# A change to a kernel

A Trainium2 kernel in Tile. Each change is traced through the code before it is run; then its result is given, and at the end why.

## The inputs

From the reference program:

~~~python
kernel_name = 'mk_adj_resnorm_d2_adj_128_ddecc1'
def setup_inputs(seed: int = 0):
    np.random.seed(seed)
    _w = jnp.asarray
    def _rec_inputs():
        import jax
        import jax.numpy as jnp
        _gk = jax.random.key(seed)
        x = -0.0005207 + 1.001 * jax.random.normal(jax.random.fold_in(_gk, 1), (3327, 128), jnp.float32)
        _a = jax.random.bernoulli(jax.random.fold_in(_gk, 2), 0.00120228, (3327, 3327))
        _a = jnp.logical_or(_a, jnp.eye(3327, dtype=bool))
        _af = _a.astype(jnp.float32)
        _af = _af * jax.random.uniform(jax.random.fold_in(_gk, 3), (3327, 3327), jnp.float32, 0.05, 1)
        adj = _af
        return x, adj
    x, adj = _rec_inputs()
    def _L0_gnn_setup():
        import jax, jax.numpy as jnp
        import numpy as np
        N = 16384
        IN_DIM = 128
        OUT_DIM = 128
        def _message(X, A, W):
            deg = jnp.sum(A, axis=1, keepdims=True)
            A_norm = A / jnp.where(deg > 0, deg, 1.0)
            return A_norm @ X @ W
        key = jax.random.key(seed)
        k1, k2, k3, k4 = jax.random.split(key, 4)
        X = jax.random.normal(k1, (N, IN_DIM), dtype=jnp.float32)
        A = jax.random.uniform(k2, (N, N), dtype=jnp.float32)
        W_in = jax.random.normal(k3, (IN_DIM, OUT_DIM), dtype=jnp.float32) / np.sqrt(IN_DIM)
        W_out = jax.random.normal(k4, (IN_DIM, OUT_DIM), dtype=jnp.float32) / np.sqrt(IN_DIM)
        return {'X': X, 'A': A, 'W_in': W_in, 'W_out': W_out}
    _L0_gnn_all = _L0_gnn_setup()
    _L0_gnn_in = {k: v for k, v in _L0_gnn_all.items() if k in ('W_in', 'W_out', )}
    del _L0_gnn_all
    def _L1_gnn_setup():
        import jax, jax.numpy as jnp
        import numpy as np
        N = 1024
        D = 128
        H = 8
        key = jax.random.key(seed)
        ks = jax.random.split(key, 7)
        s = (D * H) ** (-0.5)
        return {'x': jax.random.normal(ks[0], (N, D), dtype=jnp.float32), 'spatial_encoding': jax.random.normal(ks[1], (N, N), dtype=jnp.float32), 'edge_encoding': jax.random.normal(ks[2], (N, N), dtype=jnp.float32), 'Wq': jax.random.normal(ks[3], (D * H, D), dtype=jnp.float32) * s, 'Wk': jax.random.normal(ks[4], (D * H, D), dtype=jnp.float32) * s, 'Wv': jax.random.normal(ks[5], (D * H, D), dtype=jnp.float32) * s, 'Wo': jax.random.normal(ks[6], (D, D * H), dtype=jnp.float32) * s}
    _L1_gnn_all = _L1_gnn_setup()
    _L1_gnn_in = {k: v for k, v in _L1_gnn_all.items() if k in ('Wq', 'Wk', 'Wv', 'Wo', )}
    del _L1_gnn_all
    return {
        "x": x,
        "adj": adj,
        "L0_gnn_W_in": _L0_gnn_in["W_in"],
        "L0_gnn_W_out": _L0_gnn_in["W_out"],
        "L1_gnn_Wq": _L1_gnn_in["Wq"],
        "L1_gnn_Wk": _L1_gnn_in["Wk"],
        "L1_gnn_Wv": _L1_gnn_in["Wv"],
        "L1_gnn_Wo": _L1_gnn_in["Wo"],
    }
~~~

## The kernel

This version passes the check below. Parts that the changes do not touch are left out, as marked.

~~~python
from contextlib import ExitStack
import concourse.bass as bass
import concourse.tile as tile
from concourse import mybir
from concourse._compat import with_exitstack
from concourse.bass import ds
from concourse.masks import make_identity
F32 = mybir.dt.float32
BF16 = mybir.dt.bfloat16
U32 = mybir.dt.uint32
I32 = mybir.dt.int32
AF = mybir.ActivationFunctionType
ALU = mybir.AluOpType
AX = mybir.AxisListType
ENG = mybir.EngineType
PSUM = bass.MemoryType.PSUM
DRAM = bass.MemoryType.DRAM
P = 128
N = 3327
NT = 26
NP = NT * P
D = 128
H = 8
HEADS = D
G = NP * D
NB = 512
BLOCKS = [(n0, min(NB, N - n0)) for n0 in range(0, N, NB)]
GH = 4
NG = HEADS // GH
PARTS = 3
QROWS = [0, 0, 0, 1, 1, 2]
KROWS = [(0, 3), (3, 2), (5, 1)]
KR = 8 * len(QROWS)
VW = H + 1
CW = 10
SLOTS = 16
EPS = 1e-5
LOWEST = -3.0e38
MW = 1024
THIRD = N // 3
QUARTER = 32
STRIPE = 26
PACE = 4
LEAD = 38
TURN = 8
MIXED = (0, 2)
PAIRED = MW
SLOTS_MX = 5
def paired_from(head):
    return -head * N % (2 * D)
def bank_cuts(width):
    return [(c, min(NB, width - c)) for c in range(0, width, NB)]
@with_exitstack
def gnn_layers(ctx: ExitStack, tc: tile.TileContext, x, adj, adjt, w_in, w_out, wq, wk, wv, wo, out):
    nc = tc.nc
    const = ctx.enter_context(tc.tile_pool(name="const", bufs=1))
    dram = ctx.enter_context(tc.tile_pool(name="dram", bufs=1, space=DRAM))
    ident = const.tile([P, P], F32, name="ident")
    make_identity(nc, ident)
    eps = const.tile([P, 1], F32, name="eps")
    nc.vector.memset(eps, EPS)
    x1 = const.tile([P, NT, D], F32, name="x1")
    near = const.tile([P, NT, SLOTS], U32, name="near")
    weight = const.tile([P, NT, SLOTS], F32, name="weight")
    gain = const.tile([P, NT, SLOTS], F32, name="gain")
    bad = const.tile([1, 1], I32, name="bad")
    q_d = dram.tile([PARTS * H, G + N], BF16, name="q_d")
    k_d = dram.tile([PARTS * H, G], BF16, name="k_d")
    kk_d = dram.tile([2 * PARTS * H, G // 2], BF16, name="kk_d")
    v_d = dram.tile([G, VW], F32, name="v_d")
    qf_d = dram.tile([G, H], F32, name="qf_d")
    kf_d = dram.tile([G, H], F32, name="kf_d")
    kn_d = dram.tile([N, HEADS * H], F32, name="kn_d")
    vn_d = dram.tile([N, HEADS * H], F32, name="vn_d")
    ones_d = dram.tile([2, NP], BF16, name="ones_d")
    negmax_d = dram.tile([NG * len(BLOCKS), 2, GH * NB], BF16, name="negmax_d")
    flatmax_d = dram.tile([2, G], BF16, name="flatmax_d")
    o_d = dram.tile([H + 1, G], F32, name="o_d")
    near_d = dram.tile([G, CW], F32, name="near_d")
    def norm_stats(rows, stats, small):
        st = small.tile([P, nc.vector.BN_STATS_DIM], F32, name="st")
        nc.vector.bn_stats(st, rows)
        nc.vector.bn_aggr(stats, st)
    def apply_norm(rows, stats, small, dst):
        nt = rows.shape[1]
        std = small.tile([P, nt], F32, name="std")
        nc.scalar.activation(std, stats[:, :, 1], AF.Sqrt, bias=eps)
        rstd = small.tile([P, nt], F32, name="rstd")
        nc.vector.reciprocal(rstd, std)
        for t in range(nt):
            nc.vector.tensor_scalar(
                dst(t), rows[:, t, :], stats[:, t, 0:1], rstd[:, t : t + 1], op0=ALU.subtract, op1=ALU.mult
            )
    c_att = ExitStack()
    with ExitStack() as c0:
        keep = c0.enter_context(tc.tile_pool(name="keep", bufs=1, side="right"))
        x1t = keep.tile([P, NP], F32, name="x1t")
        ws = {name: keep.tile([P, H * D], F32, name=name) for name in ("wq", "wk", "wv")}
        with ExitStack() as c1:
            first = c1.enter_context(tc.tile_pool(name="first", bufs=1))
            x0 = first.tile([P, NT, D], F32, name="x0")
            nc.sync.dma_start(x0, x.rearrange("(t p) d -> p t d", p=P))
            for name in ("w_in", "w_out"):
                ws[name] = first.tile([P, D], F32, name=name)
            for name, w in (("w_in", w_in), ("w_out", w_out), ("wq", wq), ("wk", wk), ("wv", wv)):
                nc.gpsimd.dma_start(ws[name], w)
            ones = first.tile([2, NP], BF16, name="ones")
# ... lines 108 to 110 left out
            zeros = first.tile([1, G - HEADS * N, CW], F32, name="zeros")
# ... lines 112 to 117 left out
            big = c1.enter_context(tc.tile_pool(name="big", bufs=1))
            rows = c1.enter_context(tc.tile_pool(name="rows", bufs=6))
            small = c1.enter_context(tc.tile_pool(name="small", bufs=2))
            unread = big.tile([P, N], BF16, name="unread")
            count = big.tile([P, NT], F32, name="count")
            below = big.tile([P, NT], F32, name="below")
            top_w = big.tile([P, NT, 3 * 8], F32, name="top_w")
            top_at = big.tile([P, NT, 3 * 8], U32, name="top_at")
            slot = big.tile([P, NT, SLOTS], U32, name="slot")
            recip, yt = {}, {}
            degs = {}
            for name in ("in", "out"):
                degs[name] = big.tile([P, NT], F32, name=f"deg_{name}")
                recip[name] = big.tile([P, NT], F32, name=f"recip_{name}")
            pos = big.tile([P, NT], F32, name="pos")
            def inverse(name, ts):
                deg, r = degs[name][:, ts], recip[name][:, ts]
                nc.vector.scalar_tensor_tensor(pos[:, ts], deg, 0.0, deg, op0=ALU.is_gt, op1=ALU.mult)
                nc.vector.scalar_tensor_tensor(r, deg, 0.0, pos[:, ts], op0=ALU.is_le, op1=ALU.add)
                nc.vector.reciprocal(r, r)
            def mixed(name, t, ps):
                mix = ps.tile([P, D], F32, name="mix")
                nc.tensor.matmul(mix, yt[name][:, t * P : (t + 1) * P], ws[f"w_{name}"], start=True, stop=True)
                nc.vector.scalar_tensor_tensor(
                    x0[:, t, :], mix, recip[name][:, t : t + 1], x0[:, t, :], op0=ALU.mult, op1=ALU.add
                )
            with tc.tile_pool(name="ps_acc", bufs=1, space=PSUM) as ps_acc:
                for name, a, other in (("out", adj, "in"), ("in", adjt, "out")):
                    acc = ps_acc.tile([P, len(BLOCKS), NB], F32, name="acc")
                    deg = degs[other]
                    for t in range(NT):
                        a_t = rows.tile([P, N], F32, name="a_t")
                        (nc.sync, nc.scalar)[t % 2].dma_start(a_t, a[t * P : (t + 1) * P, :])
                        nc.scalar.activation(unread, a_t, AF.Copy, accum_out=deg[:, t : t + 1])
                        for b, (n0, w) in enumerate(BLOCKS):
                            nc.tensor.matmul(acc[:, b, :w], x0[:, t, :], a_t[:, n0 : n0 + w], start=t == 0, stop=t == NT - 1)
                        if name == "in":
                            nc.vector.tensor_reduce(below[:, t : t + 1], a_t, axis=AX.X, op=ALU.min)
                            inverse("out", slice(t, t + 1))
                            mixed("out", t, ps_acc)
                            continue
                        nc.scalar.activation(unread, a_t, AF.Sign, accum_out=count[:, t : t + 1])
                        for c in range(3):
                            part = a_t[:, c * THIRD : (c + 1) * THIRD]
                            nc.vector.max(top_w[:, t, 8 * c : 8 * c + 8], part)
                            nc.vector.max_index(top_at[:, t, 8 * c : 8 * c + 8], top_w[:, t, 8 * c : 8 * c + 8], part)
                        nc.vector.max(weight[:, t, :8], top_w[:, t, :])
                        nc.vector.max_index(slot[:, t, :8], weight[:, t, :8], top_w[:, t, :])
                        rest = small.tile([P, 3 * 8], F32, name="rest")
                        nc.vector.match_replace(rest, weight[:, t, :8], top_w[:, t, :], 0.0)
                        nc.vector.max(weight[:, t, 8:], rest)
                        nc.vector.max_index(slot[:, t, 8:], weight[:, t, 8:], rest)
                    yt[name] = big.tile([P, NP], F32, name=f"yt_{name}")
# ... lines 171 to 175 left out
            where = big.tile([P, NT, SLOTS], F32, name="where")
            slot_f = big.tile([P, NT, SLOTS], F32, name="slot_f")
            nc.vector.tensor_copy(slot_f, slot)
            at_f = big.tile([P, NT, 3 * 8], F32, name="at_f")
            nc.vector.tensor_copy(at_f, top_at)
            for c in range(1, 3):
                nc.vector.tensor_scalar(at_f[:, :, 8 * c : 8 * c + 8], at_f[:, :, 8 * c : 8 * c + 8], float(c * THIRD), None, op0=ALU.add)
            place = big.tile([P, 3 * 8], F32, name="place")
            for c in range(3 * 8):
                nc.gpsimd.memset(place[:, c : c + 1], float(c))
            for t0 in range(0, NT, 2):
                these = slice(t0, t0 + 2)
                shape = [P, 2, SLOTS, 3 * 8]
                hit = small.tile(shape, F32, name="hit")
# ... lines 190 to 195 left out
                nc.vector.tensor_mul(hit, hit, at_f[:, these, None, :].to_broadcast(shape))
                nc.vector.tensor_reduce(where[:, these, :], hit, axis=AX.X, op=ALU.add)
            nc.vector.tensor_scalar(where, where, float(N - 1), None, op0=ALU.min)
            nc.vector.tensor_copy(near, where)
            with tc.tile_pool(name="ps_mix", bufs=2, space=PSUM) as ps_mix:
                stats = big.tile([P, NT, 2], F32, name="stats")
# ... lines 202 to 205 left out
                for t0 in range(0, NT, 4):
                    tr = ps_mix.tile([P, 4, P], F32, name="tr")
# ... lines 208 to 211 left out
                over = small.tile([P, NT], F32, name="over")
                used = small.tile([P, NT, SLOTS], F32, name="used")
                nc.vector.tensor_scalar(used, weight, 0.0, None, op0=ALU.is_gt)
                nc.vector.tensor_reduce(over, used, axis=AX.X, op=ALU.add)
                nc.vector.tensor_tensor(over, over, count, op=ALU.not_equal)
                nc.vector.tensor_scalar(below, below, -1.0, 0.0, op0=ALU.mult, op1=ALU.max)
                nc.vector.tensor_add(over, over, below)
                nc.vector.tensor_tensor(used[:, :, 1:], where[:, :, 1:], where[:, :, : SLOTS - 1], op=ALU.is_equal)
                nc.vector.tensor_mul(used[:, :, 1:], used[:, :, 1:], weight[:, :, 1:])
                twice = small.tile([P, NT], F32, name="twice")
                nc.vector.tensor_reduce(twice, used[:, :, 1:], axis=AX.X, op=ALU.max)
                nc.vector.tensor_add(over, over, twice)
                most = small.tile([P, 1], F32, name="most")
                nc.vector.reduce_max(most, over, axis=AX.X)
                mark = small.tile([P, 1], F32, name="mark")
                nc.vector.tensor_scalar(mark, most, 0.0, None, op0=ALU.is_gt)
                ones = small.tile([P, 1], F32, name="ones")
                nc.vector.memset(ones, 1.0)
                marks = ps_mix.tile([1, 1], F32, name="marks", bufs=1)
                nc.tensor.matmul(marks, mark, ones, start=True, stop=True)
                nc.vector.tensor_copy(bad, marks)
        early = c_att.enter_context(tc.tile_pool(name="early", bufs=1))
        load = c_att.enter_context(tc.tile_pool(name="load", bufs=2))
        q_pool = []
        coming = {}
        def load_group(g):
            k = k_st[g % 2]
            v4 = load.tile([P, GH, NT, VW], F32, name="v4")
            heads = k_d[:, g * GH * N : g * GH * N + GH * N]
            pairs = []
            for slot, parts in KROWS:
                src = heads[: H * parts].rearrange("r (j n) -> r j n", j=GH)
                pairs.append((k[H * slot : H * slot + H * parts, :, :N], src))
                rows = slice(64 + H * slot, 64 + H * slot + H * parts)
                for j in range(GH):
                    if j not in MIXED:
                        pairs.append((k[rows, j, :N], src[:, j]))
                        continue
                    n0 = paired_from(g * GH + j)
                    at = ((g * GH + j) * N + n0) // 2
                    for s in range(2):
                        pairs.append(
                            (
                                k[rows, j, s * PAIRED // 2 : (s + 1) * PAIRED // 2],
                                kk_d.rearrange("(a d h) x -> d a h x", a=PARTS, d=2)[s, :parts, :, at : at + PAIRED // 2],
                            )
                        )
                    if n0:
                        pairs.append((k[rows, j, PAIRED : PAIRED + n0], src[:, j, :n0]))
                    pairs.append((k[rows, j, PAIRED + n0 : N], src[:, j, PAIRED + n0 :]))
            for j in range(GH):
                at = (g * GH + j) * N
                pairs.append((v4[:, j, :, :], v_d[at : at + NP, :].rearrange("(t p) w -> p t w", p=P)))
            coming[g] = pairs
            return k, v4
        def load_queries(g, b):
            n0, w = BLOCKS[b]
            wp = -(-w // P) * P
            q = q_pool[0].tile([P, GH, NB], BF16, name="q_st")
            at = g * GH * N + n0
            pairs = coming[g, b] = []
            for base in (0, 64):
                for slot, part in enumerate(QROWS):
                    r = base + H * slot
                    src = q_d[part * H : (part + 1) * H, at : at + GH * N].rearrange("h (j n) -> h j n", j=GH)
                    pairs.append((q[r : r + H, :, :wp], src[:, :, :wp]))
            return q
        groups, queries = {}, {}
        def group_of(g):
            if g not in groups:
                groups[g] = load_group(g)
            return groups[g]
        def queries_of(g, b):
            if (g, b) not in queries:
                queries[g, b] = load_queries(g, b)
            return queries[g, b]
        def begin(what):
            nc.sync.dma_start(*coming[what].pop(0))
            if not coming[what]:
                del coming[what]
        def begin_all(what):
            while what in coming:
                begin(what)
        def begin_next():
            if coming:
                begin(min(coming, key=lambda what: not isinstance(what, tuple)))
        k_st = [early.tile([P, GH, NP], BF16, name="k_st0")]
        for j in range(GH):
            nc.sync.dma_start(k_st[0][KR : KR + 2, j, :], ones_d)
        with ExitStack() as c1:
            stage = c1.enter_context(tc.tile_pool(name="stage", bufs=2, side="right"))
            vbuf = c1.enter_context(tc.tile_pool(name="vbuf", bufs=1, side="right"))
            ps_pr = c1.enter_context(tc.tile_pool(name="ps_pr", bufs=4, space=PSUM))
            v_sb = [vbuf.tile([P, D, VW], F32, name=f"v_sb{i}") for i in range(2)]
            for v in v_sb:
                nc.gpsimd.memset(v, 1.0)
            def mixed_keys(s, full, sb):
                pairs = full.rearrange("p h (c a) -> p h c a", a=2)
                both = stage.tile([P, 2, H, D // 2], F32, name="both")
                nc.gpsimd.tensor_add(both[:, 0], pairs[:, :, :, 0], pairs[:, :, :, 1])
                nc.gpsimd.tensor_sub(both[:, 1], pairs[:, :, :, 0], pairs[:, :, :, 1])
                left = stage.tile([P, 2, H, D // 2], F32, name="left", bufs=3)
                nc.scalar.mul(sb[:, 0, :, :, s], both, 0.5)
                nc.vector.scalar_tensor_tensor(left, both, 0.5, sb[:, 0, :, :, s], op0=ALU.mult, op1=ALU.subtract)
                nc.scalar.copy(sb[:, 1, :, :, s], left)
                nc.vector.tensor_sub(sb[:, 2, :, :, s], left, sb[:, 1, :, :, s])
            def store_mixed(t, sb):
                for head in range(HEADS):
                    if head % GH not in MIXED:
                        continue
                    first = (head * N + paired_from(head)) // (2 * D)
                    p0, p1 = max(first, t * P), min(first + PAIRED // (2 * D), (t + 1) * P)
                    while p0 < p1:
                        n = 1 << (p1 - p0).bit_length() - 1
                        nc.sync.dma_start(
                            kk_d[:, p0 * D : (p0 + n) * D].rearrange("r (p c) -> p r c", p=n),
                            sb[p0 - t * P : p0 - t * P + n].rearrange("p a d h s c -> p (a d h) (s c)"),
                        )
                        p0 += n
            for t in range(NT // 2):
                g = slice(2 * t * P * D, 2 * (t + 1) * P * D)
                parts_of = {}
                for name in ("wq", "wk"):
                    parts_of[name] = stage.tile([P, PARTS, H, 2, D], BF16, name="parts", bufs=3)
                both_sb = stage.tile([P, PARTS, 2, H, 2, D // 2], BF16, name="both_sb")
                for s in range(2):
                    for name in ("wq", "wk", "wv"):
                        pr = ps_pr.tile([P, H * D], F32, name="pr")
                        rows = x1t[:, 2 * t * P : 2 * (t + 1) * P].rearrange("d (p s) -> d s p", s=2)[:, s]
                        for c, w in bank_cuts(H * D):
                            nc.tensor.matmul(pr[:, c : c + w], rows, ws[name][:, c : c + w], start=True, stop=True)
                        if name == "wv":
                            v = v_sb[s]
# ... lines 345 to 347 left out
                        full = stage.tile([P, H, D], F32, name="full", bufs=4)
                        nc.scalar.mul(full.rearrange("p h c -> p (h c)"), pr, 0.5 * D**-0.5 if name == "wq" else 1.0)
                        flat = stage.tile([P, D, H], F32, name="flat", bufs=3)
                        if name == "wq":
                            nc.gpsimd.tensor_copy(flat, full.rearrange("p h c -> p c h"))
                        else:
                            nc.scalar.copy(flat, pr.rearrange("p (h c) -> p c h", h=H))
                        nc.gpsimd.dma_start(
                            (qf_d if name == "wq" else kf_d)[g, :].rearrange("(p s c) h -> p s c h", p=P, s=2)[:, s], flat
                        )
                        if name == "wk":
# ... lines 359 to 362 left out
                        left = stage.tile([P, H, D], F32, name="left", bufs=3)
# ... lines 364 to 367 left out
                        if s:
                            nc.sync.dma_start(
                                (q_d if name == "wq" else k_d)[:, g].rearrange("r (p c) -> p r c", p=P),
                                sb.rearrange("p a h s c -> p (a h) (s c)"),
                            )
                group_of(0)
                for _ in range(4 if t else 0):
                    begin_next()
            nc.scalar.activation(gain, weight, AF.Exp, scale=-2.0)
            nc.vector.tensor_scalar(gain, gain, -1.0, 1.0, op0=ALU.mult, op1=ALU.add)
    with c_att as c1:
        fixed = c1.enter_context(tc.tile_pool(name="fixed", bufs=1))
        q_pool.append(c1.enter_context(tc.tile_pool(name="q_pool", bufs=5)))
        work = c1.enter_context(tc.tile_pool(name="work", bufs=2))
        probs = c1.enter_context(tc.tile_pool(name="probs", bufs=16))
        side = c1.enter_context(tc.tile_pool(name="side", bufs=1))
        ps_e = c1.enter_context(tc.tile_pool(name="ps_e", bufs=3, space=PSUM))
        ps_m = c1.enter_context(tc.tile_pool(name="ps_m", bufs=2, space=PSUM))
        ps_o = c1.enter_context(tc.tile_pool(name="ps_o", bufs=1, space=PSUM))
        k_st.append(fixed.tile([P, GH, NP], BF16, name="k_st1"))
        for j in range(GH):
            nc.sync.dma_start(k_st[1][KR : KR + 2, j, :], ones_d)
        mxs = [fixed.tile([P, NB // P, GH, SLOTS_MX], F32, name=f"mx{i}") for i in range(2)]
        for mx in mxs:
            nc.vector.memset(mx, LOWEST)
        def items_of(mx, i):
            plain = {
                j: [([(j, c)], [(j, c + NB)], "all", [mx[:, i, j, c // MW : c // MW + 1]]) for c in range(0, 3 * MW, MW)]
                for j in range(GH)
            }
            for n, j in enumerate(MIXED):
                at = lambda slot: mx[:, i, j, slot : slot + 1]
                yield [(j, PAIRED // 2)], [(j, PAIRED)], "size", [at(1)]
                yield [(j, 0)], [(j, PAIRED + NB)], "sums", [at(0), at(3)]
                yield plain[j][2]
                yield from plain[j + 1]
            yield [(0, 3 * MW), (1, 3 * MW)], [(2, 3 * MW), (3, 3 * MW)], "tails", [mx[:, i, :, SLOTS_MX - 1]]
        def maxima():
            for g in range(NG):
                for b, (n0, w) in enumerate(BLOCKS):
                    ntl = -(-w // P)
                    k, _ = group_of(g)
                    q = queries_of(g, b)
# ... lines 411 to 417 left out
                    for i in range(ntl):
                        for n, item in enumerate(items_of(mx, i)):
                            turn()
                            if n % 2 or ntl < NB // P:
                                begin_next()
                            yield (k, q, i, *item)
                    late.append([1, lowest, (g, b, q, mx)])
            for _ in range(TURN + 4):
                turn()
                yield None
        late = []
        def turn():
            for entry in late:
                entry[0] -= 1
            while late and late[0][0] < 0:
                _, part, args = late.pop(0)
                part(*args)
        def lowest(g, b, q, mx):
            ntl = -(-BLOCKS[b][1] // P)
            nm = work.tile([P, GH, NB // P], F32, name="nm")
            nc.vector.tensor_reduce(
                nm[:, :, :ntl], mx[:, :ntl].rearrange("p i j c -> p j i c"), axis=AX.X, op=ALU.max, negate=True
            )
            two = work.tile([P, 2, GH, NB // P], BF16, name="two")
            if ntl < NB // P:
                nc.gpsimd.memset(two, 0.0)
            nc.gpsimd.tensor_copy(two[:, 0, :, :ntl], nm[:, :, :ntl])
            nc.gpsimd.tensor_sub(two[:, 1, :, :ntl], nm[:, :, :ntl], two[:, 0, :, :ntl])
            late.append([TURN, to_queries, (g, b, q, two)])
        def to_queries(g, b, q, two):
            n0, w = BLOCKS[b]
            turned = work.tile([P, 32], BF16, name="turned")
# ... lines 450 to 460 left out
            )
        sizes = []
        def max_item(item):
            k, q, i, *banks, kind, dst = item
            m = ps_m.tile([P, MW], F32, name="m")
            tail = N - 3 * MW
            for n, bank in enumerate(banks):
                width = NB if len(bank) == 1 else tail
                for x, (j, c0) in enumerate(bank):
                    at = n * NB + x * NB // 2
                    nc.tensor.matmul(
                        m[:, at : at + width],
                        q[64 : 64 + KR, j, i * P : (i + 1) * P],
                        k[64 : 64 + KR, j, c0 : c0 + width],
                        start=True,
                        stop=True,
                    )
                yield
            if kind == "size":
                sizes.append(work.tile([P, NB], F32, name="size"))
                taken = nc.scalar.activation(sizes[-1], m[:, :NB], AF.Abs)
            yield
            if kind == "sums":
                larger = work.tile([P, NB], F32, name="larger")
                nc.vector.tensor_tensor_reduce(
                    larger, sizes.pop(0), m[:, :NB], scale=1.0, scalar=LOWEST, op0=ALU.add, op1=ALU.max, accum_out=dst[0]
                )
            src = m if kind == "all" else m[:, NB:]
            if kind == "tails":
                src = m.rearrange("p (n c) -> p n c", n=GH)[:, :, :tail]
            reduced = nc.vector.tensor_reduce(dst[-1], src, axis=AX.X, op=ALU.max)
            if kind == "size":
                tc.declare_no_dep(reduced.ins, taken.ins, reason="they read two banks of one tile")
            yield
        def by_node():
            for n0 in range(0, N, STRIPE):
                n = min(STRIPE, N - n0)
                for flat, table in ((kf_d, kn_d), (v_d[:, :H], vn_d)):
                    nc.sync.dma_start(
                        table[n0 : n0 + n, :].rearrange("n (d h) -> d n h", h=H),
                        flat[: HEADS * N, :].rearrange("(d n) h -> d n h", n=N)[:, n0 : n0 + n, :],
                    )
                    yield
        def neighbours():
            wanted = [(table, t, i) for t in range(NT) for table in (kn_d, vn_d) for i in range(SLOTS)]
            gathered = []
            def gather():
                while wanted and len(gathered) < 3:
                    table, t, i = wanted.pop(0)
                    rows = side.tile([P, HEADS, H], F32, name="near_rows", bufs=4)
                    nc.gpsimd.indirect_dma_start(
                        rows.rearrange("p d h -> p (d h)"), None, table, bass.IndirectOffsetOnAxis(ap=near[:, t, i : i + 1], axis=0)
                    )
                    gathered.append(rows)
                return gathered.pop(0)
            pieces = []
            def cuts(t):
                last = min(P, N - t * P)
                whole = [(p0, QUARTER) for p0 in range(0, P, QUARTER)]
                return whole if last == P else [*whole[:-1], (96, 16), (112, last - 112)]
            def load(t):
                qn = side.tile([P, HEADS, H], F32, name="qn", bufs=2)
                nodes = qf_d[: HEADS * N, :].rearrange("(d n) h -> n d h", n=N)
                if len(cuts(t)) > P // QUARTER:
                    nc.gpsimd.memset(qn, 0.0)
                for p0, n in cuts(t):
                    pieces.append((qn[p0 : p0 + n], nodes[t * P + p0 : t * P + p0 + n]))
                return qn
            def store(t, acc):
                nodes = near_d[: HEADS * N, :].rearrange("(d n) w -> n d w", n=N)
                for p0, n in cuts(t):
                    pieces.append((nodes[t * P + p0 : t * P + p0 + n], acc[p0 : p0 + n]))
            def transfer():
                if pieces:
                    nc.sync.dma_start(*pieces.pop(0))
            qn = load(0)
            while pieces:
                transfer()
            stored = None
            for t in range(NT):
                s = side.tile([P, SLOTS, HEADS], F32, name="s")
                for i in range(SLOTS):
                    kg = gather()
                    prod = side.tile([P, HEADS, H], F32, name="prod", bufs=2)
                    nc.gpsimd.tensor_mul(prod, qn, kg)
                    half = side.tile([P, HEADS, H // 2], F32, name="half")
                    nc.gpsimd.tensor_add(half, prod[:, :, :4], prod[:, :, 4:])
                    quarter = side.tile([P, HEADS, H // 4], F32, name="quarter")
                    nc.gpsimd.tensor_add(quarter, half[:, :, :2], half[:, :, 2:])
                    nc.gpsimd.tensor_add(s[:, i, :], quarter[:, :, 0], quarter[:, :, 1])
                    nc.gpsimd.tensor_scalar(s[:, i, :], s[:, i, :], weight[:, t, i : i + 1], 1.0, op0=ALU.add, op1=ALU.mult)
                    if i == SLOTS // 2 and stored:
                        store(*stored)
                    transfer()
                    yield
                yield
                acc = side.tile([P, HEADS, CW], F32, name="acc", bufs=2)
                top = side.tile([P, HEADS], F32, name="top")
                m8 = side.tile([P, SLOTS // 2, HEADS], F32, name="prod", bufs=2)
                for i in (0, 4):
                    nc.vector.tensor_max(m8[:, i : i + 4], s[:, i : i + 4], s[:, 8 + i : 12 + i])
                    yield
                nc.vector.tensor_max(m8[:, :4], m8[:, :4], m8[:, 4:])
                yield
                nc.vector.tensor_max(m8[:, :2], m8[:, :2], m8[:, 2:4])
                nc.vector.tensor_max(top, m8[:, 0], m8[:, 1])
                yield
                nc.gpsimd.tensor_copy(acc[:, :, CW - 1], top)
                nc.gpsimd.tensor_sub(s, s, top[:, None, :].to_broadcast([P, SLOTS, HEADS]))
                yield
                for i in range(0, SLOTS, 4):
                    yield
                    nc.scalar.activation(s[:, i : i + 4], s[:, i : i + 4], AF.Exp, scale=2.0)
                nc.gpsimd.tensor_mul(s, s, gain[:, t, :, None].to_broadcast([P, SLOTS, HEADS]))
                sums = side.tile([P, SLOTS // 2, HEADS], F32, name="prod", bufs=2)
                nc.gpsimd.tensor_add(sums, s[:, : SLOTS // 2, :], s[:, SLOTS // 2 :, :])
                nc.gpsimd.tensor_add(sums[:, :4], sums[:, :4], sums[:, 4:])
                nc.gpsimd.tensor_add(sums[:, :2], sums[:, :2], sums[:, 2:4])
                nc.gpsimd.tensor_add(acc[:, :, H], sums[:, 0], sums[:, 1])
                if t + 1 < NT:
                    qn = load(t + 1)
                yield
                for i in range(SLOTS):
                    vg = gather()
# ... lines 585 to 587 left out
                    else:
                        prod = side.tile([P, HEADS, H], F32, name="prod", bufs=2)
                        nc.gpsimd.tensor_mul(prod, vg, share)
                        nc.gpsimd.tensor_add(acc[:, :, :H], acc[:, :, :H], prod)
                    transfer()
                    yield
                stored = (t, acc)
            store(*stored)
            while pieces:
                transfer()
                yield
        stream = maxima()
        beside = (x for stage in (by_node(), neighbours()) for x in stage)
        with tc.manual_schedule(engines={ENG.PE, ENG.Activation, ENG.DVE, ENG.Pool, ENG.SP}):
            def next_item():
                item = next(stream, None)
                return max_item(item) if item is not None else iter(())
            for _ in range(2 * LEAD):
                for _ in next_item():
                    pass
            o = ps_o.tile([P, NB], F32, name="o")
            nc.vector.memset(o, 0.0)
            waiting = []
            def products(now, half):
                if not waiting or waiting[0][0] > now - 2:
                    return
                _, (g, v4, t, pt, e, n0), parts = waiting[0]
                if t == 0 and half == 0:
                    return
                c, w = parts.pop(0)
                for j in range(GH):
                    nc.tensor.matmul(
# ... lines 620 to 625 left out
                if t == NT - 1:
                    o_sb = work.tile([P, NB], F32, name="o_sb")
                    nc.scalar.copy(o_sb[:, :w], o[:, :w])
                    for j in range(GH):
                        at = (g * GH + j) * N + n0
                        nc.sync.dma_start(o_d[:, at : at + w], o_sb[32 * j : 32 * j + H + 1, :w])
                if not parts:
                    waiting.pop(0)
            total = 0
            for g in range(NG):
                for b, (n0, w) in enumerate(BLOCKS):
                    k, v4 = group_of(g)
                    q = queries_of(g, b)
                    per = 1 if w == NB else 2
                    for t in range(NT):
                        pt = P if t < NT - 1 else P - (NP - N)
                        e = []
                        for j0 in range(0, GH, 2 * per):
                            m = next_item()
                            banks = []
                            for y in range(2):
                                next(m, None)
                                bank = ps_e.tile([P, per, NB // per], F32, name="e_ps")
                                for j in range(per):
# ... lines 650 to 655 left out
                                    )
                                banks.append(bank)
                            for bank in banks:
                                es = probs.tile([P, per, NB // per], F32, name="es")
                                nc.scalar.activation(es[:pt, :, :w], bank[:pt, :, :w], AF.Exp, scale=2.0)
                                e += [es[:, j, :] for j in range(per)]
                                next(m, None)
# ... lines 663 to 665 left out
                        if per == 2:
                            products(total, 1)
                        size = NB // 2 if 0 < t < NT - 1 else NB
                        waiting.append((total, (g, v4, t, pt, e, n0), [(c, min(size, w - c)) for c in range(0, w, size)]))
                        total += 1
                        if total % PACE == 0:
# ... lines 672 to 676 left out
    def last(c1, quotients):
        keep = c1.enter_context(tc.tile_pool(name="keep3", bufs=1))
        load = c1.enter_context(tc.tile_pool(name="load3", bufs=3))
        small = c1.enter_context(tc.tile_pool(name="small3", bufs=2))
        ps_t = c1.enter_context(tc.tile_pool(name="ps_t3", bufs=2, space=PSUM))
        ps_y = c1.enter_context(tc.tile_pool(name="ps_y", bufs=2, space=PSUM))
        wo_sb = keep.tile([P, H, D], F32, name="wo_sb")
        nc.scalar.dma_start(wo_sb, wo)
        x2 = keep.tile([P, NT, D], F32, name="x2")
        nc.vector.memset(x2[:, NT - 1, :], 0.0)
        stats = keep.tile([P, NT, 2], F32, name="stats3")
        for t in range(NT):
            pt = P if t < NT - 1 else P - (NP - N)
            o_t = load.tile([P, H + 1, D], F32, name="o_t")
            nc.sync.dma_start(o_t, o_d[:, t * P * D : (t + 1) * P * D].rearrange("h (p c) -> p h c", c=D))
            quotients(load, small, t, pt, o_t)
            tr = ps_t.tile([P, H, P], F32, name="tr")
            for h in range(H):
                nc.tensor.transpose(tr[:, h, :pt], o_t[:pt, h, :], ident[:pt, :pt])
            ot = load.tile([P, H, P], F32, name="ot")
            nc.scalar.copy(ot[:, :, :pt], tr[:, :, :pt])
            y = ps_y.tile([P, D], F32, name="y")
# ... lines 699 to 702 left out
        y_sb = keep.tile([P, NT, D], F32, name="y_sb")
# ... lines 704 to 708 left out
    def divide(small, pt, o_t):
        rs = small.tile([P, D], F32, name="rs")
        nc.vector.reciprocal(rs[:pt], o_t[:pt, H, :])
        nc.vector.tensor_mul(o_t[:pt, :H, :], o_t[:pt, :H, :], rs[:pt, None, :].to_broadcast([pt, H, D]))
    def joined(load, small, t, pt, o_t):
        g = slice(t * P * D, (t + 1) * P * D)
        c_t = load.tile([P, 2, D], BF16, name="c_t")
        nc.sync.dma_start(c_t, flatmax_d[:, g].rearrange("a (p c) -> p a c", c=D))
        n_t = load.tile([P, D, CW], F32, name="n_t")
        nc.sync.dma_start(n_t, near_d[g, :].rearrange("(p c) w -> p c w", c=D))
        gap = small.tile([P, D], F32, name="gap")
        nc.vector.tensor_add(gap[:pt], n_t[:pt, :, CW - 1], c_t[:pt, 0, :])
        nc.vector.tensor_add(gap[:pt], gap[:pt], c_t[:pt, 1, :])
        scales = small.tile([P, 2, D], F32, name="scales")
        nc.scalar.activation(scales[:pt, 0, :], gap[:pt], AF.Relu)
        nc.scalar.activation(scales[:pt, 1, :], gap[:pt], AF.Relu, scale=-1.0)
        nc.scalar.activation(scales[:pt], scales[:pt], AF.Exp, scale=-2.0)
        sums = small.tile([P, 2, D], F32, name="sums")
        nc.vector.tensor_mul(sums[:pt, 0, :], o_t[:pt, H, :], scales[:pt, 0, :])
        nc.vector.tensor_mul(sums[:pt, 1, :], n_t[:pt, :, H], scales[:pt, 1, :])
        nc.vector.tensor_add(sums[:pt, 0, :], sums[:pt, 0, :], sums[:pt, 1, :])
        nc.vector.reciprocal(sums[:pt, 1, :], sums[:pt, 0, :])
        nc.vector.tensor_mul(scales[:pt], scales[:pt], sums[:pt, 1:2, :].to_broadcast([pt, 2, D]))
        nc.vector.tensor_mul(o_t[:pt, :H, :], o_t[:pt, :H, :], scales[:pt, 0:1, :].to_broadcast([pt, H, D]))
        more = load.tile([P, H, D], F32, name="more", bufs=2)
# ... lines 734 to 747 left out
def general_stacks(nc, load, q_d, k_d, at, n0, w):
    k4 = load.tile([P, 2, NP], BF16, name="k4")
    q4 = load.tile([P, 2, NB], BF16, name="q4")
    for j in range(GH):
        r0, y = 64 * (j % 2), j // 2
        for slot, parts in KROWS:
            r = r0 + H * slot
            nc.sync.dma_start(k4[r : r + H * parts, y, :], k_d[: H * parts, ds(at + j * N, NP)])
        for slot, part in enumerate(QROWS):
            r = r0 + H * slot
            nc.sync.dma_start(q4[r : r + H, y, :w], q_d[part * H : (part + 1) * H, ds(at + j * N + n0, w)])
    return k4, q4
@with_exitstack
def general_maxima(ctx, tc, adj, q_d, k_d, ident, dram):
    nc = tc.nc
    negmax_d = dram.tile([2, G], BF16, name="general_negmax_d")
    adj_pool = ctx.enter_context(tc.tile_pool(name="g_adj", bufs=1))
    load = ctx.enter_context(tc.tile_pool(name="g_load", bufs=2))
    work = ctx.enter_context(tc.tile_pool(name="g_work", bufs=2))
    ps_s = ctx.enter_context(tc.tile_pool(name="g_ps_s", bufs=3, space=PSUM))
    ps_t = ctx.enter_context(tc.tile_pool(name="g_ps_t", bufs=2, space=PSUM))
    cuts = [(m0, min(MW, N - m0)) for m0 in range(0, N, MW)]
    for n0, w in BLOCKS:
        ntl = -(-w // P)
        a_n = adj_pool.tile([P, NB // P, N], F32, name="a_n")
        for i in range(ntl):
            nc.sync.dma_start(a_n[:, i, :], adj[n0 + i * P : n0 + (i + 1) * P, :])
        with tc.For_i(0, NG, 1) as it:
            k4, q4 = general_stacks(nc, load, q_d, k_d, it * (GH * N), n0, ntl * P)
            mx = work.tile([P, GH, ntl, len(cuts)], F32, name="mx")
            for i in range(ntl):
                for c, (m0, mw) in enumerate(cuts):
                    for j in range(GH):
                        r = slice(64 * (j % 2), 64 * (j % 2) + KR)
                        s = ps_s.tile([P, MW], F32, name="s")
# ... lines 783 to 790 left out
                        full = work.tile([P, MW], F32, name="full")
# ... lines 792 to 801 left out
            nm = work.tile([P, GH * ntl], F32, name="nm")
            nc.vector.tensor_reduce(nm, mx.rearrange("p j i c -> p (j i) c"), axis=AX.X, op=ALU.max, negate=True)
            tr = ps_t.tile([GH * ntl, P], F32, name="tr")
            nc.tensor.transpose(tr, nm, ident)
            two = [work.tile([GH * ntl, P], BF16, name=f"two{a}") for a in range(2)]
# ... lines 807 to 823 left out
def general_sums(ctx, tc, adjt, q_d, k_d, v_d, ones_d, negmax_d, o_d):
    nc = tc.nc
    adj_pool = ctx.enter_context(tc.tile_pool(name="g_adjt", bufs=1))
    load = ctx.enter_context(tc.tile_pool(name="g_load2", bufs=2))
    probs = ctx.enter_context(tc.tile_pool(name="g_probs", bufs=6))
    work = ctx.enter_context(tc.tile_pool(name="g_work2", bufs=2))
    ps_s = ctx.enter_context(tc.tile_pool(name="g_ps_s2", bufs=3, space=PSUM))
    ps_o = ctx.enter_context(tc.tile_pool(name="g_ps_o", bufs=2, space=PSUM))
    for n0, w in BLOCKS:
        a_m = adj_pool.tile([P, NT, NB], F32, name="a_m")
# ... lines 834 to 837 left out
        with tc.For_i(0, NG, 1) as it:
            k4, q4 = general_stacks(nc, load, q_d, k_d, it * (GH * N), n0, w)
            v4 = load.tile([P, GH, NT, VW], F32, name="v4")
# ... lines 841 to 846 left out
            o = ps_o.tile([P, NB], F32, name="o")
            pending = None
            for t in range(NT + 1):
                now = []
                if t < NT:
                    pt = P if t < NT - 1 else P - (NP - N)
                    for j0 in range(0, GH, 2):
                        s = ps_s.tile([P, 2, NB], F32, name="s")
# ... lines 855 to 857 left out
                        e = probs.tile([P, 2, NB], F32, name="e")
# ... lines 859 to 871 left out
            o_sb = work.tile([P, NB], F32, name="o_sb")
# ... lines 873 to 876 left out
def kernel(x, adj, L0_gnn_W_in, L0_gnn_W_out, L1_gnn_Wq, L1_gnn_Wk, L1_gnn_Wv, L1_gnn_Wo):
# ... lines 878 to 880 left out
    def padded(a):
        full = np.zeros((NP, a.shape[1]), a.dtype)
        full[:N] = a
        return full
    def by_component(w):
        return np.asarray(w).reshape(D, H, D).transpose(2, 1, 0).reshape(D, H * D)
# ... lines 887 to 900 left out
    args = [nc.dram_tensor(k, v.shape, mybir.dt.from_np(v.dtype), kind="ExternalInput").ap() for k, v in arrays.items()]
    out = nc.dram_tensor("out_dram", (N, D), F32, kind="ExternalOutput").ap()
# ... lines 903 to 907 left out
~~~

## The check

Each version is built for the chip and then run in the instruction-level simulator with its race detector on. The run must end, and the outputs must be finite and agree with the reference within bounds. A version can fail by a data race, a semaphore race, a deadlock, NaN or inf, wrong values, a read of memory that it has not written, or a refusal by the build. The simulator fills memory that was never written with NaN and refuses most reads of bytes that still belong to an earlier tile. Tile gives a tile its slot at its first write; tiles of one tag take their slots in the order in which the code first writes them, while other ready work may be reordered; a deadlock over slots is found when the kernel is built.

## Change 1, to the kernel above

~~~diff
--- before.py
+++ after.py
@@ -44,8 +44,9 @@
 LEAD = 38
 TURN = 8
 MIXED = (0, 2)
-PAIRED = MW
-SLOTS_MX = 5
+PAIRED = 768
+HALF = PAIRED // 2
+SLOTS_MX = 6
 def paired_from(head):
     return -head * N % (2 * D)
 def bank_cuts(width):
@@ -248,17 +249,19 @@
                         pairs.append((k[rows, j, :N], src[:, j]))
                         continue
                     n0 = paired_from(g * GH + j)
+                    n1 = n0 + PAIRED + NB - HALF
                     at = ((g * GH + j) * N + n0) // 2
-                    for s in range(2):
+                    for s, c0 in ((1, 0), (0, NB)):
                         pairs.append(
                             (
-                                k[rows, j, s * PAIRED // 2 : (s + 1) * PAIRED // 2],
-                                kk_d.rearrange("(a d h) x -> d a h x", a=PARTS, d=2)[s, :parts, :, at : at + PAIRED // 2],
+                                k[rows, j, c0 : c0 + HALF],
+                                kk_d.rearrange("(a d h) x -> d a h x", a=PARTS, d=2)[s, :parts, :, at : at + HALF],
                             )
                         )
+                    pairs.append((k[rows, j, HALF:NB], src[:, j, n0 + PAIRED : n1]))
                     if n0:
-                        pairs.append((k[rows, j, PAIRED : PAIRED + n0], src[:, j, :n0]))
-                    pairs.append((k[rows, j, PAIRED + n0 : N], src[:, j, PAIRED + n0 :]))
+                        pairs.append((k[rows, j, NB + HALF : NB + HALF + n0], src[:, j, :n0]))
+                    pairs.append((k[rows, j, NB + HALF + n0 : N], src[:, j, n1:]))
             for j in range(GH):
                 at = (g * GH + j) * N
                 pairs.append((v4[:, j, :, :], v_d[at : at + NP, :].rearrange("(t p) w -> p t w", p=P)))
@@ -397,8 +400,8 @@
             }
             for n, j in enumerate(MIXED):
                 at = lambda slot: mx[:, i, j, slot : slot + 1]
-                yield [(j, PAIRED // 2)], [(j, PAIRED)], "size", [at(1)]
-                yield [(j, 0)], [(j, PAIRED + NB)], "sums", [at(0), at(3)]
+                yield [(j, 0)], [(j, MW)], "size", [at(1)]
+                yield [(j, NB)], [(j, MW + NB)], "sums", [at(0), at(3), at(4)]
                 yield plain[j][2]
                 yield from plain[j + 1]
             yield [(0, 3 * MW), (1, 3 * MW)], [(2, 3 * MW), (3, 3 * MW)], "tails", [mx[:, i, :, SLOTS_MX - 1]]
@@ -477,18 +480,20 @@
                     )
                 yield
             if kind == "size":
-                sizes.append(work.tile([P, NB], F32, name="size"))
-                taken = nc.scalar.activation(sizes[-1], m[:, :NB], AF.Abs)
+                sizes.append((work.tile([P, HALF], F32, name="size"), m))
+                taken = nc.scalar.activation(sizes[-1][0], m[:, :HALF], AF.Abs)
             yield
             if kind == "sums":
-                larger = work.tile([P, NB], F32, name="larger")
+                size, m_size = sizes.pop(0)
+                nc.vector.tensor_reduce(dst[2], m_size[:, HALF:NB], axis=AX.X, op=ALU.max)
+                larger = work.tile([P, HALF], F32, name="larger")
                 nc.vector.tensor_tensor_reduce(
-                    larger, sizes.pop(0), m[:, :NB], scale=1.0, scalar=LOWEST, op0=ALU.add, op1=ALU.max, accum_out=dst[0]
+                    larger, size, m[:, :HALF], scale=1.0, scalar=LOWEST, op0=ALU.add, op1=ALU.max, accum_out=dst[0]
                 )
-            src = m if kind == "all" else m[:, NB:]
+            src = m if kind == "all" else m[:, NB:] if kind == "size" else m[:, HALF:]
             if kind == "tails":
                 src = m.rearrange("p (n c) -> p n c", n=GH)[:, :, :tail]
-            reduced = nc.vector.tensor_reduce(dst[-1], src, axis=AX.X, op=ALU.max)
+            reduced = nc.vector.tensor_reduce(dst[1] if kind == "sums" else dst[0], src, axis=AX.X, op=ALU.max)
             if kind == "size":
                 tc.declare_no_dep(reduced.ins, taken.ins, reason="they read two banks of one tile")
             yield
~~~

### Trace

1. The diff, hunk by hunk.
- Constants: `PAIRED` 1024 to 768, new `HALF` = 384, `SLOTS_MX` 5 to 6. They size `mx`, `size` and `larger`, and enter `store_mixed`.
- `load_group`: a new column layout of rows 64 and up of `k` for heads 0 and 2 of a group, with one more DMA.
- `items_of`: new start columns for the "size" and "sums" items, and a third `mx` slot for "sums".
- `max_item`: `sizes` now holds the PSUM tile `m` (pool `ps_m`, `bufs=2`); a new DVE reduce reads `m_size[:, HALF:NB]` in the next item; "sums" reduces `m[:, HALF:]`; the destination index changes.

2. Layout of `k`. Is every column 0..N written? Differences (`s` = 1) fill 0:384, plain keys 384:512, sums (`s` = 0) 512:896, `src[:, j, :n0]` fills 896:896+n0, the rest 896+n0:3327. With `n1 = n0 + 768 + 512 - 384 = n0 + 896`, the piece `src[n0+768 : n1]` has 128 columns, equal to `HALF:NB`. The last source `src[n1:]` has 3327 − 896 − n0 columns, equal to its destination. N mod 256 = 255, so `paired_from(head)` = head: 0, 2, ..., 126. Keys 0:n0 and n0+768:N are plain, n0:n0+768 are paired: all 3327 are covered once.

3. `kk_d` written before read? `first = (head * N + n0) // 256` = 13·head, since head·3328/256 = 13·head. `PAIRED // (2 * D)` = 3 rows are stored at `p0 * D`: columns 1664·head to 1664·head + 384. The load uses `at = head * 3328 // 2` = 1664·head and width `HALF` = 384. Head 126 reads 209664:210048, inside `G // 2` = 212992. Three rows are cut as n = 2, then n = 1, by the `bit_length` line. Write and read ranges match. The call of `store_mixed` is left out.

4. Values of the maxima. The "size" item computes columns 0:512 into bank 0 of `m` and 1024:1536 into bank 1. The "sums" item computes 512:1024 and 1536:2048. `plain[j][2]` covers 2048:3072, the tails 3072:3327. |difference| from `m[:, :HALF]` of "size" is added to `m[:, :HALF]` of "sums" (columns 512:896), which gives the larger of each pair. `m[:, HALF:]` of "sums" is columns 896:1024 and 1536:2048, all plain. `m_size[:, HALF:NB]` is columns 384:512, plain. All scores are covered.

5. Slots of `mx`. A mixed head writes 1 (size), 0, 3, 4 (sums: `accum_out=dst[0]`, `dst[1]`, `dst[2]`), 2 (plain) and 5 (tails). A plain head writes 0, 1, 2, 5; slots 3 and 4 keep `LOWEST` from `nc.vector.memset(mx, LOWEST)`. `dst[0]` equals the old `dst[-1]` for the one-element lists. Growth of `mx` is small; `size` and `larger` shrink.

6. Operand legality. The new reduce has one fp32 PSUM input and an SBUF output on DVE. `tensor_tensor_reduce` has one PSUM input. `m[:, HALF:]` spans two banks in one read, as `src = m` for kind "all" also needs; the Trainium skill, Advanced Engine Details and Errata, states that trn2 lets a single instruction read several PSUM banks.

7. Slots of tag `m`. The size tile now lives until the DVE reduce in the "sums" item. Items run A (size), B (sums), C (plain). With `bufs=2`, A takes slot 0, B slot 1, and C needs slot 0 after A's last reader. That reader, `tensor_reduce(dst[2], m_size[...])`, is traced after B's third `yield`. In the lead loop `for _ in next_item(): pass` drains each item, so C's matmuls are traced later. In the main loop each item has four resumptions: bank 0, bank 1, Abs, reduces. The printed loop gives two `next(m, None)` in `for y in range(2)` and two in `for bank in banks`; lines 650 to 655 and 663 to 665 are left out. B's reduces are therefore traced before C is fetched. The new reduce waits on A's matmul, on earlier DVE work and, where tracked, on A's Abs, all traced earlier. No cycle follows from the printed lines.

8. Bank conflict on tile A. Bank 0 of A is now read by two engines: `nc.scalar.activation(sizes[-1][0], m[:, :HALF], AF.Abs)` on ACT and `tensor_reduce(dst[2], m_size[:, HALF:NB], ...)` on DVE. The Trainium skill, PSUM — Partial Sum Buffer, states that a ScalarE read and a VectorE read of one bank and quadrant collide even on disjoint columns. Columns 0:384 and 384:512 are the same bank, on all 128 partitions. What orders them?
- Data: `tensor_tensor_reduce` reads `size` and so waits for the Abs, but it is traced after the new reduce, so it does not cover it.
- Tile serializes same-bank pairs of two engines within a tensor. `tc.declare_no_dep(reduced.ins, taken.ins, ...)` removes at most the edge between A's bank-1 reduce and the Abs; it does not name the new reduce.
- The DVE order is A's `reduced` (reads `m[:, NB:]`, edge to Abs waived), then the new reduce. The existence of the waiver suggests that its author expected Tile to draw an edge between an ACT read and a DVE read of this tile. If tracking is by pair or by bank, the new reduce gets its own wait on the Abs. If the tracker keeps only the latest accessor of the tile, `reduced` would shadow the Abs and the new reduce, on the same engine, would get none. The Trainium skill does not say which holds, and the printed lines waive one pair only.

9. Remaining neighbours. The waived pair is still Abs on bank 0 (`:HALF`) against `m[:, NB:]` on bank 1, so its reason stays true. In B both readers of bank 0 are DVE instructions, and ACT does not read B. C's matmul into slot 0 follows the release of A, which depends on all accessors, the new reduce included. `coming[g]` gains three DMAs per mixed head (one per `KROWS` entry), six per group; the lines of `maxima` that drain the list are partly left out, and `begin_all` loops until the list is empty.

10. Weighing. Layout, `kk_d` ranges, score coverage, `mx` slots and `ps_m` slots close by count. The riskiest new access is the DVE read `m_size[:, HALF:NB]` beside the ACT Abs on bank 0 of the same tile. It is closed by Tile's same-bank serialization, since the `declare_no_dep` line names only `reduced` and `taken`. A race there is possible but does not follow from printed lines; a slot deadlock in the left-out lines ranks lower. The version is expected to pass.

Verdict before the run: it passes the check (chance of passing: 66 in 100).

### Result

The version passed the check. It also gave the right result on a Trainium2 chip.

## Why change 1 passed

A near version failed with a data race:

~~~text
PsumBankConflict: PSUM bank conflict (core 0): Activation READ(m_2868) and the earlier DVE READ(m_2868) both use PSUM bank 3, partitions 0-31, and nothing orders them: the earlier instruction is DVE instruction #771 and engine Activation is only synchronized with DVE instructions through #768.
Prior Instruction I-2873 : DVE TensorReduce wait:S[PE_49]>=601 out=[dt.float32@mx0_2848_set+1:[[80, 128], [1, 1]]] in=[dt.float32@m_2868_set+384:[[1024, 128], [1, 640]]] op=AluOpType.max axis=AxisListType.X  update:S[DVE_49]++1
[cut]
~~~

From that version to this one:

~~~diff
--- before.py
+++ after.py
@@ -47,5 +47,5 @@
 PAIRED = 768
 HALF = PAIRED // 2
-SLOTS_MX = 5
+SLOTS_MX = 6
 def paired_from(head):
     return -head * N % (2 * D)
@@ -402,5 +402,5 @@
                 at = lambda slot: mx[:, i, j, slot : slot + 1]
                 yield [(j, 0)], [(j, MW)], "size", [at(1)]
-                yield [(j, NB)], [(j, MW + NB)], "sums", [at(0), at(3)]
+                yield [(j, NB)], [(j, MW + NB)], "sums", [at(0), at(3), at(4)]
                 yield plain[j][2]
                 yield from plain[j + 1]
@@ -481,16 +481,18 @@
                 yield
             if kind == "size":
-                sizes.append(work.tile([P, HALF], F32, name="size"))
-                taken = nc.scalar.activation(sizes[-1], m[:, :HALF], AF.Abs)
+                sizes.append((work.tile([P, HALF], F32, name="size"), m))
+                taken = nc.scalar.activation(sizes[-1][0], m[:, :HALF], AF.Abs)
             yield
             if kind == "sums":
+                size, m_size = sizes.pop(0)
+                nc.vector.tensor_reduce(dst[2], m_size[:, HALF:NB], axis=AX.X, op=ALU.max)
                 larger = work.tile([P, HALF], F32, name="larger")
                 nc.vector.tensor_tensor_reduce(
-                    larger, sizes.pop(0), m[:, :HALF], scale=1.0, scalar=LOWEST, op0=ALU.add, op1=ALU.max, accum_out=dst[0]
+                    larger, size, m[:, :HALF], scale=1.0, scalar=LOWEST, op0=ALU.add, op1=ALU.max, accum_out=dst[0]
                 )
-            src = m if kind == "all" else m[:, HALF:]
+            src = m if kind == "all" else m[:, NB:] if kind == "size" else m[:, HALF:]
             if kind == "tails":
                 src = m.rearrange("p (n c) -> p n c", n=GH)[:, :, :tail]
-            reduced = nc.vector.tensor_reduce(dst[-1], src, axis=AX.X, op=ALU.max)
+            reduced = nc.vector.tensor_reduce(dst[1] if kind == "sums" else dst[0], src, axis=AX.X, op=ALU.max)
             if kind == "size":
                 tc.declare_no_dep(reduced.ins, taken.ins, reason="they read two banks of one tile")
~~~

The most exposed place is bank 0 (columns 0:512) of the "size" item's tile `m`, which ACT reads in `nc.scalar.activation(sizes[-1][0], m[:, :HALF], AF.Abs)`. The Trainium skill, PSUM — Partial Sum Buffer, states that ScalarE and VectorE reads of one bank and quadrant collide even on disjoint columns. The line `tc.declare_no_dep(reduced.ins, taken.ins, ...)` removes the ordering between that Abs and `reduced`, so `reduced` must stay out of bank 0.

The near version broke this with `src = m if kind == "all" else m[:, HALF:]`. The message shows a DVE TensorReduce reading `m_2868_set+384` for 640 columns (384:1024) into `mx0_2848_set+1`, which is `at(1)`, the "size" slot. Columns 384:512 share a bank with the Activation read of the same tile, which is the Abs, the only ACT read of `m` in the printed lines, and the message says nothing orders them. Message and page agree.

This version keeps the waiver, but `m[:, NB:] if kind == "size"` confines the waived reduce to columns 512:1024, bank 1. Columns 384:512 go to a separate `nc.vector.tensor_reduce(dst[2], m_size[:, HALF:NB], ...)` in the "sums" item. The waiver does not name it, so it keeps the ordering that Tile draws for two engines on one bank of a tile; the race detector raised nothing there. A version with that edge waived too: not run.

The trace in hindsight. Steps 8 and 9 decided it: step 9 checked that the waived pair still reads two banks (`:HALF` against `m[:, NB:]`), which is the line the near version lacked, and step 8 noted that the waiver does not name the new reduce. The pass settles step 8's doubt that `reduced` might shadow the Abs and leave the new reduce unordered, for this schedule, and step 10's lower-ranked slot deadlock in the left-out lines. Steps 3, 7 and 9 rested partly on left-out lines (the call of `store_mixed`, the main loop, `maxima`), and step 8 on Tile's tracking, which no printed line shows.

To carry over. When a change moves a column boundary inside a PSUM tile whose two readers are covered by `declare_no_dep`, recompute the bank of each named read in 512-column fp32 units. A read that must share a bank with the other engine belongs in an instruction that the waiver does not name.
